# Software pipelining of the first node phase (`nodes_one`): double and quadruple buffers, reordered engine streams and an unrolled loop

A Trainium2 kernel in raw Bass, reviewed for correctness before it was run.

## The reference

~~~python
import numpy as np
import jax
import jax.numpy as jnp
def _softmax(x, axis=-1):
    return jax.nn.softmax(x, axis=axis)
def _gelu(x):
    return jax.nn.gelu(x, approximate=True)
def _silu(x):
    return jax.nn.silu(x)
def _sigmoid(x):
    return jax.nn.sigmoid(x)
def _layernorm(x, axis=-1, eps=1e-05):
    m = jnp.mean(x, axis=axis, keepdims=True)
    v = jnp.var(x, axis=axis, keepdims=True)
    return (x - m) / jnp.sqrt(v + eps)
def _scatter_add(tgt, idx, src, axis=0):
    return tgt.at[idx].add(src)
def _segment_sum(src, seg, n):
    return jax.ops.segment_sum(src, seg, n)
kernel_name = 'mk_gnn_resnorm_d2_gnn_r8_95a7a4'
def setup_inputs(seed: int=0):
    np.random.seed(seed)
    _w = jnp.asarray
    def _rec_inputs():
        import jax
        import jax.numpy as jnp
        _gk = jax.random.key(seed)
        x = -0.0003713 + 1 * jax.random.normal(jax.random.fold_in(_gk, 1), (12500, 128), jnp.float32)
        _s = jax.random.randint(jax.random.fold_in(_gk, 2), (200000,), 0, 12500, jnp.int32)
        _d = jax.random.randint(jax.random.fold_in(_gk, 3), (200000,), 0, 12500, jnp.int32)
        _loop = jnp.arange(12500, dtype=jnp.int32)
        src = jnp.concatenate([_s, _d, _loop])
        dst = jnp.concatenate([_d, _s, _loop])
        _o = jnp.argsort(dst, stable=True)
        src = src[_o]
        dst = dst[_o]
        edge_attr_64 = -7.08334e-05 + 0.999895 * jax.random.normal(jax.random.fold_in(_gk, 12), (412500, 64), jnp.float32)
        edge_weight = jax.random.uniform(jax.random.fold_in(_gk, 14), (412500,), jnp.float32, 0.0, 1)
        return (x, src, dst, edge_attr_64, edge_weight)
    x, src, dst, edge_attr_64, edge_weight = _rec_inputs()
    def _L0_gnn_setup():
        import jax, jax.numpy as jnp
        import numpy as np
        N_NODES = 12500
        N_EDGES = 200000
        EMB = 128
        key = jax.random.key(seed)
        k1, k2, k3, k4, k5, k6 = jax.random.split(key, 6)
        embeddings = jax.random.normal(k1, (N_NODES, EMB), dtype=jnp.float32)
        edge_row = jax.random.randint(k2, (N_EDGES,), 0, N_NODES, dtype=jnp.int32)
        edge_col = jax.random.randint(k3, (N_EDGES,), 0, N_NODES, dtype=jnp.int32)
        edge_val = jax.random.uniform(k4, (N_EDGES,), dtype=jnp.float32)
        W1 = jax.random.normal(k5, (EMB, EMB), dtype=jnp.float32) * (1.0 / np.sqrt(EMB))
        W2 = jax.random.normal(k6, (EMB, EMB), dtype=jnp.float32) * (1.0 / np.sqrt(EMB))
        return {'embeddings': embeddings, 'edge_row': edge_row, 'edge_col': edge_col, 'edge_val': edge_val, 'W1': W1, 'W2': W2}
    _L0_gnn_all = _L0_gnn_setup()
    _L0_gnn_in = {k: v for k, v in _L0_gnn_all.items() if k in ('W1', 'W2')}
    del _L0_gnn_all
    def _L1_gnn_setup():
        import jax, jax.numpy as jnp
        import numpy as np
        N, E, D, H, ED = (6250, 75000, 128, 8, 64)
        DH = D // H
        SCALE = DH ** (-0.5)
        key = jax.random.key(seed)
        ks = jax.random.split(key, 12)
        s = 1.0 / np.sqrt(D)
        se = 1.0 / np.sqrt(ED)
        return {'x': jax.random.normal(ks[0], (N, D), jnp.float32), 'edge_attr': jax.random.normal(ks[1], (E, ED), jnp.float32), 'Wq': jax.random.uniform(ks[2], (D, D), jnp.float32, -s, s), 'bq': jnp.zeros((D,), jnp.float32), 'Wk': jax.random.uniform(ks[3], (D, D), jnp.float32, -s, s), 'bk': jnp.zeros((D,), jnp.float32), 'Wv': jax.random.uniform(ks[4], (D, D), jnp.float32, -s, s), 'bv': jnp.zeros((D,), jnp.float32), 'We': jax.random.uniform(ks[5], (ED, D), jnp.float32, -se, se), 'be': jnp.zeros((D,), jnp.float32), 'Wo': jax.random.uniform(ks[6], (D, D), jnp.float32, -s, s), 'bo': jnp.zeros((D,), jnp.float32), 'edge_index': jax.random.randint(ks[7], (2, E), 0, N, jnp.int32)}
    _L1_gnn_all = _L1_gnn_setup()
    _L1_gnn_in = {k: v for k, v in _L1_gnn_all.items() if k in ('Wq', 'bq', 'Wk', 'bk', 'Wv', 'bv', 'We', 'be', 'Wo', 'bo')}
    del _L1_gnn_all
    return {'x': x, 'src': src, 'dst': dst, 'edge_attr_64': edge_attr_64, 'edge_weight': edge_weight, 'L0_gnn_W1': _L0_gnn_in['W1'], 'L0_gnn_W2': _L0_gnn_in['W2'], 'L1_gnn_Wq': _L1_gnn_in['Wq'], 'L1_gnn_bq': _L1_gnn_in['bq'], 'L1_gnn_Wk': _L1_gnn_in['Wk'], 'L1_gnn_bk': _L1_gnn_in['bk'], 'L1_gnn_Wv': _L1_gnn_in['Wv'], 'L1_gnn_bv': _L1_gnn_in['bv'], 'L1_gnn_We': _L1_gnn_in['We'], 'L1_gnn_be': _L1_gnn_in['be'], 'L1_gnn_Wo': _L1_gnn_in['Wo'], 'L1_gnn_bo': _L1_gnn_in['bo']}
def reference(x, src, dst, edge_attr_64, edge_weight, L0_gnn_W1, L0_gnn_W2, L1_gnn_Wq, L1_gnn_bq, L1_gnn_Wk, L1_gnn_bk, L1_gnn_Wv, L1_gnn_bv, L1_gnn_We, L1_gnn_be, L1_gnn_Wo, L1_gnn_bo):
    import jax
    import jax.numpy as jnp
    def _L0_gnn_ref(embeddings, edge_row, edge_col, edge_val, W1, W2):
        import jax, jax.numpy as jnp
        import numpy as np
        N_NODES = 12500
        N_EDGES = 200000
        EMB = 128
        gathered = embeddings[edge_col] * edge_val[:, None]
        relevant = jax.ops.segment_sum(gathered, edge_row, num_segments=N_NODES)
        non_interactive = relevant @ W1
        interactive = relevant * embeddings @ W2
        return non_interactive + interactive
    def _L1_gnn_ref(x, edge_attr, Wq, bq, Wk, bk, Wv, bv, We, be, Wo, bo, edge_index):
        import jax, jax.numpy as jnp
        import numpy as np
        N, E, D, H, ED = (6250, 75000, 128, 8, 64)
        DH = D // H
        SCALE = DH ** (-0.5)
        src, dst = (edge_index[0], edge_index[1])
        n = x.shape[0]
        q = (x @ Wq + bq).reshape(n, H, DH)
        k = (x @ Wk + bk).reshape(n, H, DH)
        v = (x @ Wv + bv).reshape(n, H, DH)
        e = (edge_attr @ We + be).reshape(-1, H, DH)
        q_dst = q[dst]
        k_src = k[src]
        logits = ((q_dst * k_src).sum(-1) + (q_dst * e).sum(-1)) * SCALE
        m = jax.ops.segment_max(logits, dst, num_segments=n)
        ex = jnp.exp(logits - m[dst])
        denom = jax.ops.segment_sum(ex, dst, num_segments=n)
        attn = ex / denom[dst]
        messages = attn[..., None] * v[src]
        out = jax.ops.segment_sum(messages, dst, num_segments=n)
        out = out.reshape(n, D)
        return out @ Wo + bo
    edge_index = jnp.stack([src, dst])
    x = _layernorm(x + _L0_gnn_ref(x, src, dst, edge_weight, L0_gnn_W1, L0_gnn_W2), axis=-1)
    x = _layernorm(x + _L1_gnn_ref(x, edge_attr_64, L1_gnn_Wq, L1_gnn_bq, L1_gnn_Wk, L1_gnn_bk, L1_gnn_Wv, L1_gnn_bv, L1_gnn_We, L1_gnn_be, L1_gnn_Wo, L1_gnn_bo, edge_index), axis=-1)
    return x
_drawn_inputs = setup_inputs
def setup_inputs(seed=0):
    import zlib
    import numpy as np
    out = dict(_drawn_inputs(seed))
    spreads = {'L1_gnn_bq': (0.0, 0.8),
     'L1_gnn_bk': (0.0, 0.8),
     'L1_gnn_bv': (0.0, 0.1),
     'L1_gnn_be': (0.0, 0.8),
     'L1_gnn_bo': (0.0, 0.1)}
    factors = {'edge_attr_64': 2.721, 'L1_gnn_We': 2.712}
    for name, (base, spread) in spreads.items():
        noise = np.random.default_rng([zlib.crc32(name.encode()), seed]).standard_normal(out[name].shape)
        drawn = base * np.exp(spread * noise) if base else spread * noise
        out[name] = jnp.asarray(drawn.astype(out[name].dtype))
    for name, factor in factors.items():
        out[name] = (out[name] * factor).astype(out[name].dtype)
    return out
~~~

## The kernel before

This version passed the check below.

Parts that the change does not touch are left out, as marked.

~~~python
from contextlib import ExitStack
import concourse.bass as bass
from concourse import mybir
F32 = mybir.dt.float32
I32 = mybir.dt.int32
BF16 = mybir.dt.bfloat16
ALU = mybir.AluOpType
ACT = mybir.ActivationFunctionType
AX_X = mybir.AxisListType.X
P = 128
G = 8
REPLICAS = 4
BIG = 1.0e30
EPS = 1.0e-5
NB = 4 * P
def load_starts(eng, regs, words, top):
    eng.load(regs, words)
    return [eng.snap(r, min_val=0, max_val=top) for r in regs]
class Step:
    def __init__(self, u, k, unroll):
        self.u, self.k, self.unroll = u, k, unroll
    def plus(self, d):
# ... lines 23 to 49 left out
def build_gnn(nc, x, src, dst, edge_attr, edge_weight, W1, W2, Wq, bq, Wk, bk, Wv, bv, We, be, Wo, bo, out):
    N, D = x.shape
    E, ED = edge_attr.shape
    H = 8
    DH = D // H
    SCALE = float(DH) ** -0.5
    assert D == P and ED == 64 and N >= NB
    NG = -(-E // (G * P))
    T = NG * G
    NC = -(-T // P)
    TP = NC * P
    PAD_DST = N + P
    FULL_ROWS = E // P
    TAIL = E - FULL_ROWS * P
    LAST = N - P
    GP = G * P
    GH = G * H
    dst_pad = nc.dram_tensor("dst_pad", (1 + TP * P + 1,), I32).ap()
    src_flat = nc.dram_tensor("src_flat", (TP * P,), F32).ap()
    rel_flat = nc.dram_tensor("rel_flat", (TP * P,), F32).ap()
    marks = nc.dram_tensor("marks", (TP, 4, P), F32).ap()
    whole = nc.dram_tensor("whole", (2, TP), F32).ap()
    src_cols = nc.dram_tensor("src_cols", (P, TP), I32).ap()
    starts = nc.dram_tensor("starts", (TP,), I32).ap()
    firsts = nc.dram_tensor("firsts", (TP,), I32).ap()
    rel_sum = [nc.dram_tensor(f"rel_sum{r}", (N + P, D), F32).ap() for r in range(REPLICAS)]
    x1_rows = nc.dram_tensor("x1_rows", (N, D), F32).ap()
    q_rows = nc.dram_tensor("q_rows", (N, D), F32).ap()
    kv_rows = nc.dram_tensor("kv_rows", (N, 2 * D), F32).ap()
    with ExitStack() as outer:
        passed = outer.enter_context(nc.semaphore("passed"))
        def keep(name, shape, dt=F32):
            return outer.enter_context(nc.sbuf_tensor(name, shape, dt))
# ... lines 83 to 91 left out
        with ExitStack() as mid:
            def sb(name, shape, dt=F32):
                return mid.enter_context(nc.sbuf_tensor(name, shape, dt))
# ... lines 95 to 100 left out
def prepare(nc, e):
    N, E, NC, TP = e["N"], e["E"], e["NC"], e["TP"]
    FULL_ROWS, TAIL, PAD_DST, LAST = e["FULL_ROWS"], e["TAIL"], e["PAD_DST"], e["LAST"]
# ... lines 104 to 109 left out
    FC = FULL_ROWS // P
    FR = FULL_ROWS - FC * P
    ZW = (N + P) * P // P // 4
    with ExitStack() as ctx:
        def sb(name, shape, dt=F32):
            return ctx.enter_context(nc.sbuf_tensor(name, shape, dt))
        def sem(name):
            return ctx.enter_context(nc.semaphore(name))
# ... lines 118 to 129 left out
        psum = [ctx.enter_context(nc.psum_tensor(f"turn{i}", [P, 512], F32)) for i in range(2)]
# ... lines 131 to 134 left out
        with nc.Block() as block:
# ... lines 136 to 141 left out
            def _(sp):
# ... lines 143 to 179 left out
                with nc.allow_non_contiguous_dma(reason="one word for each tile, once"):
                    sp.dma_start(whole[0].rearrange("(c p e) -> p c e", p=P, e=1), mark_t[:, 2, :, P - 1:P]
                                 ).then_inc(prep_stored, 16)
                    sp.dma_start(whole[1].rearrange("(c p e) -> p c e", p=P, e=1), mark_t[:, 3, :, 0:1]
                                 ).then_inc(prep_stored, 16)
                sp.wait_ge(prep_stored, 16 * (4 * REPLICAS + 10))
            @block.vector
            def _(dve):
# ... lines 188 to 197 left out
                nc.vector.tensor_scalar(later[:], iota_n[:], part[:, 0:1], None, ALU.is_ge)
                nc.vector.tensor_scalar(ident[:], iota_n[:], part[:, 0:1], None, ALU.is_equal).then_inc(const_done, 1)
                dve.wait_ge(loaded, 9 * 16)
                nc.vector.tensor_copy(srcf_t[:], src_t[:]).then_inc(vec, 1)
# ... lines 202 to 212 left out
                dve.wait_ge(copied, NC)
                nc.vector.tensor_scalar(w_t[:], nrel_t[:], -1.0, None, ALU.mult).then_inc(vec, 1)
                dve.wait_ge(vec, 8)
                nc.vector.memset(prev_t[:], 1).then_inc(vec, 1)
# ... lines 217 to 223 left out
                nc.vector.tensor_tensor_scan(flat(mark_t[:, 2]), flat(prev_t[:]), flat(mark_t[:, 0]), 0.0,
                                             ALU.mult, ALU.min).then_inc(vec, 1)
                nc.vector.tensor_tensor_scan(flat(mark_t[:, 3])[:, ::-1], flat(next_t[:])[:, ::-1],
                                             flat(mark_t[:, 1])[:, ::-1], 0.0, ALU.mult, ALU.min).then_inc(vec, 1)
            @block.tensor
            def _(pe):
                pe.wait_ge(const_done, 3)
                pe.wait_ge(vec, 4)
                for c in range(NC):
                    if c >= 2:
                        pe.wait_ge(copied, c - 1)
                    for i, a in enumerate((srcf_t, nrel_t, w_t)):
                        last = nc.tensor.transpose(psum[c % 2][:, i * P:(i + 1) * P], a[:, c, :], ident[:])
                    last.then_inc(turned, 1)
            @block.scalar
            def _(act):
                for c in range(NC):
                    act.wait_ge(turned, c + 1)
                    cols = slice(c * P, (c + 1) * P)
                    for i, a in enumerate((src_col, neg_rel, w_col)):
                        last = nc.scalar.activation(a[:, cols], psum[c % 2][:, i * P:(i + 1) * P], ACT.Copy)
                    last.then_inc(copied, 1)
        with nc.Block() as block:
            @block.vector
# ... lines 248 to 254 left out
def neighbours(nc, e):
    N, D, NG, T, GP, LAST = e["N"], e["D"], e["NG"], e["T"], e["GP"], e["LAST"]
# ... lines 257 to 259 left out
    with ExitStack() as ctx:
        def sb(name, shape, dt=F32):
            return ctx.enter_context(nc.sbuf_tensor(name, shape, dt))
        def sem(name):
            return ctx.enter_context(nc.semaphore(name))
# ... lines 265 to 276 left out
        coef_ps = [ctx.enter_context(nc.psum_tensor(f"coef_ps{i}", [P, 4, P], F32)) for i in range(2)]
        sum_ps = [ctx.enter_context(nc.psum_tensor(f"sum_ps{i}", [P, 4, P], F32)) for i in range(2)]
# ... lines 279 to 282 left out
        PER = G // REPLICAS
        with nc.Block() as block:
            @block.sync
            def _(sp):
# ... lines 287 to 289 left out
                def body(s):
                    b = s.turn(2)
                    wait(sp, masks, 2 * G * (s.g - 1))
                    sp.dma_start(src_bc[:, b, :], src_flat[bass.ds(s.g * GP, GP)].rearrange("(a e) -> a e", a=1)
                                 .to_broadcast([P, GP])).then_inc(src_in[b], 16)
                    wait_alone(sp, sum_done, 2 * (s.g - 1), passed)
                    start = load_starts(sp, regs, start_row[0:1, bass.ds(s.g * G, G)], LAST)
                    for j in range(G):
                        sp.dma_start(x_win[:, b, j, :], x[bass.ds(start[j], P), :]).then_inc(x_in[b], 16)
                steps(sp, NG, 2, 2, 1, body)
            @block.vector
            def _(dve):
                nc.vector.tensor_scalar(rel_col[:], neg_rel[:, 0:T], -1.0, None, ALU.mult).then_inc(rel_ready, 1)
                dve.wait_ge(rel_ready, 1)
                def body(s):
                    b = s.turn(2)
                    dve.wait_ge(src_in[b], s.uses(2) * 16)
                    wait(dve, coef_done, 2 * (s.g - 1))
                    wait(dve, rows, s.g)
                    for j in range(G):
                        t = bass.ds(s.g * G + j, 1)
# ... lines 311 to 314 left out
                        nc.vector.tensor_scalar(spread[:, b, j, :], iota_n[:], rel_col[:, t], w_col[:, t],
                                                ALU.is_equal, ALU.mult).then_inc(masks, 1)
                    src8 = src_col[:, bass.ds(s.g * G, G)]
                    nc.vector.tensor_scalar(to_dump[:, b, :], src8, -1.0, dump_row[:, 0:1], ALU.mult, ALU.add
# ... lines 319 to 325 left out
                    for r in range(REPLICAS):
                        wait(dve, added[r], 16 * PER * (s.g - 1))
                    nc.vector.tensor_tensor(row[:, b, :], moved[:, b, :], src8, ALU.add).then_inc(rows, 1)
                steps(dve, NG, 2, 2, 1, body)
            @block.tensor
            def _(pe):
                def body(s):
                    b = s.turn(2)
                    for k in range(2):
                        wait(pe, coef_out, 2 * s.g - 1 + k)
                        pe.wait_ge(masks, s.g * 2 * G + G * (k + 1))
                        for i in range(4):
                            j = 4 * k + i
                            last = nc.tensor.matmul(coef_ps[k][:, i, :], spread[:, b, j, :], same[:, b, j, :],
                                                    start=True, stop=True)
                        last.then_inc(coef_done, 1)
                    pe.wait_ge(x_in[b], s.uses(2) * 16 * G)
                    for k in range(2):
                        pe.wait_ge(coef_out, s.g * 2 + k + 1)
                        wait(pe, sum_out, 2 * s.g - 1 + k)
                        for i in range(4):
                            j = 4 * k + i
                            last = nc.tensor.matmul(sum_ps[k][:, i, :], coef[:, b, j, :], x_win[:, b, j, :],
                                                    start=True, stop=True)
                        last.then_inc(sum_done, 1)
                steps(pe, NG, 2, 2, 1, body)
            @block.scalar
# ... lines 353 to 368 left out
            def _(pool):
                def body(s):
                    b = s.turn(2)
                    pool.wait_ge(rows, s.g + 1)
                    for j in range(G):
                        r, before = j % REPLICAS, j // REPLICAS
                        if j % 4 == 0:
                            pool.wait_ge(sum_out, s.g * 2 + j // 4 + 1)
                        wait_alone(pool, added[r], (s.g * PER + before) * 16, passed)
                        pool.indirect_dma_start(
                            out=rel_sum[r], out_offset=bass.IndirectOffsetOnAxis(ap=row[:, b, j:j + 1], axis=0),
                            in_=sums[:, b, j, :], in_offset=None, compute_op=ALU.add,
                            bounds_check=N + P - 1).then_inc(added[r], 16)
                steps(pool, NG, 2, 2, 1, body)
                for r in range(REPLICAS):
                    pool.wait_ge(added[r], 16 * PER * NG)
class Chain:
    def __init__(self, eng, sem, per, i):
        self.eng, self.sem, self.per, self.base, self.n = eng, sem, per, i * per, 0
    def mark(self, ins):
        self.n += 1
        ins.then_inc(self.sem, 1)
    def settle(self):
        self.eng.wait_ge(self.sem, self.base + self.n)
    def link(self, ins):
        self.mark(ins)
        self.settle()
    def close(self):
        assert self.n == self.per, self.n
def layer_norm(nc, ch, i, passed, y, stats, mv, rstd, var_ready, rooted, out, done):
    for j in range(4):
        ch.mark(nc.vector.bn_stats(stats[:, j, :], y[:, j, :]))
    ch.settle()
    ch.eng.sem_inc(passed, 1)
    for j in range(4):
        ch.mark(nc.vector.bn_aggr(mv[:, j, :], stats[:, j, :]))
    ch.settle()
    nc.vector.tensor_scalar(rstd[:, 0, :], mv[:, :, 1], EPS, None, ALU.add).then_inc(var_ready, 1)
    ch.eng.wait_ge(rooted, i + 1)
    ch.link(nc.vector.reciprocal(rstd[:, 2, :], rstd[:, 1, :]))
    for j in range(4):
        nc.vector.tensor_scalar(out[:, j, :], y[:, j, :], mv[:, j, 0:1], rstd[:, 2, j:j + 1],
                                ALU.subtract, ALU.mult).then_inc(done, 1)
def node_steps(eng, N, body):
    full = N // NB
    body(0, 0)
    with eng.Fori(1, full) as i:
        body(i, i * NB)
    body(full, N - NB)
def nodes_one(nc, e):
    N, D = e["N"], e["D"]
    x, rel_sum, x1_rows, q_rows, kv_rows = e["x"], e["rel_sum"], e["x1_rows"], e["q_rows"], e["kv_rows"]
    ident = e["ident"]
    assert N % NB != 0
    with ExitStack() as ctx:
        def sb(name, shape, dt=F32):
            return ctx.enter_context(nc.sbuf_tensor(name, shape, dt))
        def ps(name):
            return ctx.enter_context(nc.psum_tensor(name, [P, 4, P], F32))
        def sem(name):
            return ctx.enter_context(nc.semaphore(name))
        w12 = sb("w12", [P, 2, D])
        wqkv = sb("wqkv", [P, 3, D])
        bias = sb("bias", [P, 4, D])
        xb = sb("xb", [P, 4, D])
        rep = sb("rep", [P, REPLICAS, 4 * D])
        pair = sb("pair", [P, 2, 4, D])
        half_sum = sb("half_sum", [P, 2, 4 * D])
        pair_t = sb("pair_t", [P, 2, 4, P])
        y = sb("y", [P, 4, D])
        stats = sb("stats", [P, 4, 6])
        mv = sb("mv", [P, 4, 2])
        rstd = sb("rstd", [P, 3, 4])
        x1 = sb("x1", [P, 4, D])
        x1_t = sb("x1_t", [P, 4, P])
        qkv = sb("qkv", [P, 4, 3, D])
        pair_ps = [ps("pair_ps0"), ps("pair_ps1")]
        y_ps, x1_ps = ps("y_ps"), ps("x1_ps")
        qkv_ps = [ps(f"qkv_ps{j}") for j in range(4)]
        w_in, bias_ready, in_x, summed, pair_turned, pair_out, y_done = (sem("n1_" + n) for n in (
            "w_in", "bias_ready", "in_x", "summed", "pair_turned", "pair_out", "y_done"))
        var_ready, rooted, x1_ready, x1_turned, x1_out, qkv_done, qkv_ready, stored, ch1 = (sem("n1_" + n) for n in (
            "var_ready", "rooted", "x1_ready", "x1_turned", "x1_out", "qkv_done", "qkv_ready", "stored", "chain"))
        CH = 2 + 1 + 4 + 4 + 1
        with nc.Block() as block:
            @block.sync
            def _(sp):
                for i, w in enumerate((e["W1"], e["W2"])):
                    sp.dma_start(w12[:, i, :], w).then_inc(w_in, 16)
                for i, w in enumerate((e["Wq"], e["Wk"], e["Wv"])):
                    sp.dma_start(wqkv[:, i, :], w).then_inc(w_in, 16)
                for i, b in enumerate((e["bq"], e["bk"], e["bv"], e["be"])):
                    sp.dma_start(bias[:, i, :], b.rearrange("(a d) -> a d", a=1).to_broadcast([P, D])
                                 ).then_inc(w_in, 16)
                def body(i, row0):
                    wait_alone(sp, x1_ready, i * 4, e["passed"])
                    rows = bass.ds(row0, NB)
                    sp.dma_start(xb[:], x[rows, :].rearrange("(p j) d -> p j d", j=4)).then_inc(in_x, 16)
                    for r in range(REPLICAS):
                        sp.dma_start(rep[:, r, :], rel_sum[r][rows, :].rearrange("(p j) d -> p (j d)", j=4)
                                     ).then_inc(in_x, 16)
                node_steps(sp, N, body)
            @block.vector
            def _(dve):
                dve.wait_ge(w_in, 9 * 16)
                nc.vector.tensor_tensor(bias[:, 1, :], bias[:, 1, :], bias[:, 3, :], ALU.add).then_inc(bias_ready, 1)
                dve.wait_ge(bias_ready, 1)
                def body(i, row0):
                    ch = Chain(dve, ch1, CH, i)
                    dve.wait_ge(in_x, (i + 1) * 16 * (1 + REPLICAS))
                    ch.mark(nc.vector.tensor_tensor(half_sum[:, 0, :], rep[:, 0, :], rep[:, 1, :], ALU.add))
                    ch.mark(nc.vector.tensor_tensor(half_sum[:, 1, :], rep[:, 2, :], rep[:, 3, :], ALU.add))
                    ch.settle()
                    wait(dve, pair_turned, i * 2)
                    nc.vector.tensor_tensor(pair[:, 0].rearrange("p j d -> p (j d)"), half_sum[:, 0, :],
                                            half_sum[:, 1, :], ALU.add).then_inc(summed, 1)
                    dve.wait_ge(summed, i * 2 + 1)
                    nc.vector.tensor_tensor(pair[:, 1], pair[:, 0], xb[:], ALU.mult).then_inc(summed, 1)
                    dve.wait_ge(y_done, i + 1)
                    ch.link(nc.vector.tensor_tensor(y[:], xb[:], y_ps[:], ALU.add))
                    wait(dve, stored, i * 48)
                    layer_norm(nc, ch, i, e["passed"], y, stats, mv, rstd, var_ready, rooted, x1, x1_ready)
                    for j in range(4):
                        dve.wait_ge(qkv_done, i * 4 + j + 1)
                        nc.vector.tensor_tensor(qkv[:, j], qkv_ps[j][:, 0:3, :], bias[:, 0:3, :], ALU.add
                                                ).then_inc(qkv_ready, 1)
                    ch.close()
                node_steps(dve, N, body)
            @block.tensor
            def _(pe):
                pe.wait_ge(w_in, 9 * 16)
                def body(i, row0):
                    for k in range(2):
                        pe.wait_ge(summed, i * 2 + k + 1)
                        wait(pe, pair_out, i * 2 - 1 + k)
                        for j in range(4):
                            last = nc.tensor.transpose(pair_ps[k][:, j, :], pair[:, k, j, :], ident[:])
                        last.then_inc(pair_turned, 1)
                    pe.wait_ge(pair_out, i * 2 + 2)
                    for j in range(4):
                        nc.tensor.matmul(y_ps[:, j, :], pair_t[:, 0, j, :], w12[:, 0, :], start=True, stop=False)
                        last = nc.tensor.matmul(y_ps[:, j, :], pair_t[:, 1, j, :], w12[:, 1, :], start=False, stop=True)
                    last.then_inc(y_done, 1)
                    pe.wait_ge(x1_ready, i * 4 + 4)
                    for j in range(4):
                        last = nc.tensor.transpose(x1_ps[:, j, :], x1[:, j, :], ident[:])
                    last.then_inc(x1_turned, 1)
                    pe.wait_ge(x1_out, i + 1)
                    for j in range(4):
                        wait(pe, qkv_ready, i * 4 - 3 + j)
                        nc.tensor.matmul(qkv_ps[j][:, 0:3, :], x1_t[:, j, :], wqkv[:], start=True, stop=True
                                         ).then_inc(qkv_done, 1)
                node_steps(pe, N, body)
            @block.scalar
            def _(act):
                def body(i, row0):
                    for k in range(2):
                        act.wait_ge(pair_turned, i * 2 + k + 1)
                        wait(act, y_done, i)
                        nc.scalar.activation(pair_t[:, k], pair_ps[k][:], ACT.Copy).then_inc(pair_out, 1)
                    act.wait_ge(var_ready, i + 1)
                    nc.scalar.activation(rstd[:, 1, :], rstd[:, 0, :], ACT.Sqrt).then_inc(rooted, 1)
                    act.wait_ge(x1_turned, i + 1)
                    wait(act, qkv_done, i * 4)
                    nc.scalar.activation(x1_t[:], x1_ps[:], ACT.Copy).then_inc(x1_out, 1)
                node_steps(act, N, body)
            @block.gpsimd
            def _(pool):
                def body(i, row0):
                    wait(pool, stored, i * 48)
                    rows = bass.ds(row0, NB)
                    wait_alone(pool, x1_ready, i * 4 + 4, e["passed"])
                    pool.dma_start(x1_rows[rows, :].rearrange("(p j) d -> p j d", j=4), x1[:]).then_inc(stored, 16)
                    wait_alone(pool, qkv_ready, i * 4 + 4, e["passed"])
                    pool.dma_start(q_rows[rows, :].rearrange("(p j) d -> p j d", j=4), qkv[:, :, 0, :]
                                   ).then_inc(stored, 16)
                    pool.dma_start(kv_rows[rows, :].rearrange("(p j) d -> p j d", j=4),
                                   qkv[:, :, 1:3, :].rearrange("p j a d -> p j (a d)")).then_inc(stored, 16)
                node_steps(pool, N, body)
                pool.wait_ge(stored, (N // NB + 1) * 48)
def attention_and_out(nc, e):
    N, D, H, DH, ED = e["N"], e["D"], e["H"], e["DH"], e["ED"]
    NG, T, GP, GH, LAST, E, SCALE = e["NG"], e["T"], e["GP"], e["GH"], e["LAST"], e["E"], e["SCALE"]
    ident, iota_n, part, neg_part, neg_rel = e["ident"], e["iota_n"], e["part"], e["neg_part"], e["neg_rel"]
    with ExitStack() as ctx:
        def sb(name, shape, dt=F32):
            return ctx.enter_context(nc.sbuf_tensor(name, shape, dt))
        def sem(name):
            return ctx.enter_context(nc.semaphore("at_" + name))
        acc = sb("acc", [P, 2, N])
        head_of = sb("head_of", [P, H])
        head_of_t = sb("head_of_t", [H, P])
        row_head = sb("row_head", [GH, H])
        row_head_t = sb("row_head_t", [H, GH])
        row_tile = sb("row_tile", [GH, G])
        attention(nc, e, locals())
        nodes_two(nc, e, acc)
def attention(nc, e, m):
    N, D, H, DH, ED = e["N"], e["D"], e["H"], e["DH"], e["ED"]
    NG, T, GP, GH, LAST, E, SCALE = e["NG"], e["T"], e["GP"], e["GH"], e["LAST"], e["E"], e["SCALE"]
    ident, iota_n, part, neg_part, neg_rel = e["ident"], e["iota_n"], e["part"], e["neg_part"], e["neg_rel"]
    acc, head_of, head_of_t = m["acc"], m["head_of"], m["head_of_t"]
    row_head, row_head_t, row_tile = m["row_head"], m["row_head_t"], m["row_tile"]
    q_rows, kv_rows, edge_attr = e["q_rows"], e["kv_rows"], e["edge_attr"]
    rel_flat, marks, whole, src_cols = e["rel_flat"], e["marks"], e["whole"], e["src_cols"]
    starts, firsts, passed = e["starts"], e["firsts"], e["passed"]
    LONG = (E - (NG - 1) * GP) // P
    SHORT = E - (NG - 1) * GP - LONG * P
    with ExitStack() as ctx:
        def sb(name, shape, dt=F32):
            return ctx.enter_context(nc.sbuf_tensor(name, shape, dt))
        def sem(name):
            return ctx.enter_context(nc.semaphore("at_" + name))
        we2 = sb("we2", [P, 2, D])
        start_row = sb("at_start_row", [1, T], I32)
        first_row = sb("first_row", [1, NG], I32)
        src_idx = sb("src_idx", [P, 3, G], I32)
        kv = sb("kv", [P, 3, G, 2 * D])
        attr = sb("attr", [P, 2, G, ED])
        attr_t = sb("attr_t", [P, G // 2, P])
        rel_bc = sb("rel_bc", [P, 2, GP])
        q_win = sb("q_win", [P, 2, G, D])
        mark = sb("mark", [GH, 2, 4, P])
        whole_row = sb("whole_row", [H, 2, 2, G])
        pick = sb("pick", [P, 2, GP])
# ... lines 594 to 611 left out
        attr_ps = ctx.enter_context(nc.psum_tensor("attr_ps", [P, G // 2, P], F32))
        ke_ps = [ctx.enter_context(nc.psum_tensor(f"ke_ps{i}", [P, 4, P], F32)) for i in range(2)]
        q_ps = [ctx.enter_context(nc.psum_tensor(f"q_ps{i}", [P, 4, P], F32)) for i in range(2)]
        misc = ctx.enter_context(nc.psum_tensor("misc_ps", [P, 512], F32))
        out_ps = [ctx.enter_context(nc.psum_tensor(f"out_ps{i}", [P, 2, 2, P], F32)) for i in range(2)]
# ... lines 617 to 637 left out
        with nc.Block() as block:
# ... lines 639 to 669 left out
            def _(pe):
                pe.wait_ge(c_b, 2)
                pe.wait_ge(const_ready, 2)
                nc.tensor.transpose(misc[0:H, 0:GH], row_head[:], ident[0:GH, 0:GH]).then_inc(head_t, 1)
                nc.tensor.transpose(misc[0:H, GH:GH + P], head_of[:], ident[:]).then_inc(head_t, 1)
            @block.scalar
            def _(act):
# ... lines 677 to 679 left out
        with nc.Block() as block:
            @block.sync
            def _(sp):
                regs = [sp.alloc_register(f"q_start{j}") for j in range(G)]
                def body(n):
                    b, b3 = n.turn(2), n.turn(3)
                    last = not n.before(NG - 1)
                    if not (isinstance(n.u, int) and n.k < 3):
                        sp.wait_ge(kv_in[b3], (n.uses(3) - 1) * 16 * G)
                    sp.dma_start(src_idx[:, b3, :], src_cols[:, bass.ds(n.g * G, G)]).then_inc(idx_in[b3], 16)
                    wait(sp, pick_dist, n.g - 1)
                    sp.dma_start(rel_bc[:, b, :], rel_flat[bass.ds(n.g * GP, GP)].rearrange("(a e) -> a e", a=1)
# ... lines 692 to 698 left out
                    else:
                        sp.dma_start(attr[:, b, :, :], edge_attr[bass.ds(n.g * GP, GP), :].rearrange(
                            "(j p) f -> p j f", p=P)).then_inc(attr_in[b], 16)
                    wait_alone(sp, q_done, 2 * (n.g - 1), passed)
                    start = load_starts(sp, regs, start_row[0:1, bass.ds(n.g * G, G)], LAST)
                    for j in range(G):
                        sp.dma_start(q_win[:, b, j, :], q_rows[bass.ds(start[j], P), :]).then_inc(q_in[b], 16)
                    wait(sp, drop_ready, n.g - 1)
                    tile = bass.ds(n.g * G, G)
# ... lines 708 to 714 left out
            def _(pool):
                def body(n):
                    b3 = n.turn(3)
                    wait_alone(pool, idx_in[b3], n.uses(3) * 16, passed)
                    wait_alone(pool, msg_ready, n.g - 2, passed)
                    for j in range(G):
                        pool.indirect_dma_start(
# ... lines 722 to 726 left out
            def _(pe):
                def turn_attr(n):
                    b = n.turn(2)
                    last = not n.before(NG - 1)
                    pe.wait_ge(attr_in[b], n.uses(2) * 16 + (16 if last else 0))
                    wait(pe, attr_out, n.g)
                    for i in range(G // 2):
                        mm = nc.tensor.transpose(attr_ps[:, i, :], attr[:, b, 2 * i:2 * i + 2, :].rearrange(
                            "p j f -> p (j f)"), ident[:])
                    mm.then_inc(attr_turned, 1)
                def q_half(n, k):
                    b = n.turn(2)
                    pe.wait_ge(pick_ready, n.g + 1)
                    pe.wait_ge(q_in[b], n.uses(2) * 16 * G)
                    wait(pe, q_out, 2 * n.g - 1 + k)
                    for i in range(4):
                        j = 4 * k + i
                        mm = nc.tensor.matmul(q_ps[k][:, i, :], q_win[:, b, j, :], pick[:, b, j * P:(j + 1) * P],
                                              start=True, stop=True)
                    mm.then_inc(q_done, 1)
                def ke_half(n, k):
                    pe.wait_ge(kv_in[n.turn(3)], n.uses(3) * 16 * G)
                    pe.wait_ge(attr_out, n.g + 1)
                    wait(pe, prod_ready, 2 * n.g - 1 + k)
                    for i in range(4):
# ... lines 752 to 754 left out
                        mm = nc.tensor.matmul(ke_ps[k][:, i, :], we2[:, j % 2, :], attr_t[:, j // 2, :],
                                              start=False, stop=True)
                    mm.then_inc(ke_done, 1)
                def logits(n):
                    wait(pe, logit_out, n.g)
                    for j in range(G):
                        if j % 4 == 0:
                            pe.wait_ge(prod_ready, 2 * n.g + 1 + j // 4)
                        mm = nc.tensor.matmul(logit_ps[:, j * H:(j + 1) * H], prod[:, j * P:(j + 1) * P], head_of[:],
                                              start=True, stop=True)
                    mm.then_inc(logit_done, 1)
                def turn_logits(n):
                    wait_alone(pe, logit_out, n.g + 1, passed)
                    nc.tensor.transpose(turned_ps, logit[:], ident[:]).then_inc(logit_turned, 1)
                def gather_ends(n):
                    wait_alone(pe, ends_ready, 2 * (n.g + 1), passed)
                    nc.tensor.matmul(ends_ps, row_head[:], ends[:], start=True, stop=True).then_inc(ends_done, 1)
                def spread_carry(n):
                    wait_alone(pe, carry_ready, 3 * (n.g + 1), passed)
                    nc.tensor.matmul(flow_ps, row_head_t[:], carry[:, n.turn(2), :], start=True, stop=True
                                     ).then_inc(flow_done, 1)
                def turn_peak(c):
                    wait_alone(pe, peak_ready, c.g + 1, passed)
                    nc.tensor.transpose(peak_ps, peak[:], ident[0:GH, 0:GH])
                    wait_alone(pe, drop_ready, c.g + 1, passed)
                    nc.tensor.matmul(drop_ps, head_of_t[:], drop[:], start=True, stop=True).then_inc(peak_turned, 1)
                def body(c):
                    n = c.plus(1)
# ... lines 783 to 795 left out
                    for p2 in range(G // 2):
                        wait(pe, summed, c.g * G + 2 * p2 - 2)
                        for i in range(2):
                            j = 2 * p2 + i
                            nc.tensor.matmul(out_ps[p2 % 2][:, i, 0, :], msg[:, j, :], put[:, c.turn(2), j, :], start=True,
                                             stop=True)
                            mm = nc.tensor.matmul(out_ps[p2 % 2][:, i, 1, :], weight[:, j, :], put[:, c.turn(2), j, :],
                                                  start=True, stop=True)
                        mm.then_inc(out_done, 1)
                        if more and p2 == 0:
                            turn_logits(n)
# ... lines 807 to 822 left out
            def _(dve):
                regs = [dve.alloc_register(f"window{j}") for j in range(G)]
                first_reg = [dve.alloc_register("first_node")]
                def prod_half(n, k):
# ... lines 827 to 830 left out
                    nc.vector.tensor_tensor(prod[:, cols], ke_ps[k][:].rearrange("p i e -> p (i e)"), q_edge[:, cols],
                                            ALU.mult).then_inc(prod_ready, 1)
                def scan_forward(c):
                    b = c.turn(2)
                    dve.wait_ge(logit_turned, c.g + 1)
                    dve.wait_ge(mark_in[b], c.uses(2) * 32)
                    nc.vector.tensor_tensor_scan(fwd[:], mark[:, b, 0, :], turned_ps, -BIG, ALU.add, ALU.max
                                                 ).then_inc(scan, 1)
                def scan_back(c):
                    b = c.turn(2)
                    dve.wait_ge(scan, c.g * 3 + 1)
                    nc.vector.tensor_tensor_scan(both[:, ::-1], mark[:, b, 1, ::-1], fwd[:, ::-1], -BIG,
                                                 ALU.add, ALU.max).then_inc(scan, 1)
                    nc.vector.tensor_copy(carry[:, b, 0:1], carry[:, 1 - b, G:G + 1]).then_inc(scan, 1)
                def place_ends(c):
# ... lines 846 to 850 left out
                def carry_over(c):
                    b = c.turn(2)
                    dve.wait_ge(ends_done, c.g + 1)
                    nc.vector.tensor_tensor_scan(carry[:, b, 1:G + 1], whole_row[:, b, 0, :], ends_ps[:, 0:G],
                                                 carry[:, b, 0:1], ALU.add, ALU.max).then_inc(carry_ready, 1)
                    nc.vector.tensor_tensor_scan(carry[:, b, G + 1:2 * G + 1][:, ::-1], whole_row[:, b, 1, ::-1],
                                                 ends_ps[:, G:2 * G][:, ::-1], -BIG, ALU.add, ALU.max
                                                 ).then_inc(carry_ready, 1)
                    nc.vector.memset(carry[:, b, 2 * G + 1:2 * G + 2], -BIG).then_inc(carry_ready, 1)
                def row_inflow(c):
                    dve.wait_ge(flow_done, c.g + 1)
                    nc.vector.tensor_tensor_reduce(
                        out=scrap[:, 0:G], in0=flow_ps[:, 0:G], in1=row_tile[:], scale=1.0, scalar=0.0,
                        op0=ALU.mult, op1=ALU.add, accum_out=inflow[:, 0:1]).then_inc(peak_chain, 1)
                    nc.vector.tensor_tensor_reduce(
                        out=scrap[:, G:2 * G], in0=flow_ps[:, G + 2:2 * G + 2], in1=row_tile[:], scale=1.0,
                        scalar=0.0, op0=ALU.mult, op1=ALU.add, accum_out=inflow[:, 1:2]).then_inc(peak_chain, 1)
                def row_peaks(c):
                    b = c.turn(2)
                    dve.wait_ge(peak_chain, c.g * 3 + 2)
                    nc.vector.scalar_tensor_tensor(out=peak_a[:], in0=mark[:, b, 2, :], scalar=inflow[:, 0:1],
                                                   in1=both[:], op0=ALU.add, op1=ALU.max).then_inc(peak_chain, 1)
                    dve.wait_ge(peak_chain, c.g * 3 + 3)
                    nc.vector.scalar_tensor_tensor(out=peak[:], in0=mark[:, b, 3, :], scalar=inflow[:, 1:2],
                                                   in1=peak_a[:], op0=ALU.add, op1=ALU.max).then_inc(peak_ready, 1)
                    dve.wait_ge(peak_ready, c.g + 1)
                    nc.vector.scalar_tensor_tensor(
# ... lines 878 to 976 left out
def nodes_two(nc, e, acc):
    N, D, x1_rows, out = e["N"], e["D"], e["x1_rows"], e["out"]
    with ExitStack() as ctx:
        def sb(name, shape, dt=F32):
            return ctx.enter_context(nc.sbuf_tensor("n2_" + name, shape, dt))
        def sem(name):
            return ctx.enter_context(nc.semaphore("n2_" + name))
# ... lines 984 to 994 left out
        y_ps = ctx.enter_context(nc.psum_tensor("n2_y_ps", [P, 4, P], F32))
        w_in, in_x, att_ready, y_done, y_read, var_ready, rooted, res_ready, stored, chain = (sem(n) for n in (
            "w_in", "in_x", "att_ready", "y_done", "y_read", "var_ready", "rooted", "res_ready", "stored", "chain"))
        CH = 1 + 1 + 4 + 4 + 1
# ... lines 999 to 1053 left out
_INS = ["x", "src", "dst", "edge_attr_64", "edge_weight", "L0_gnn_W1", "L0_gnn_W2", "L1_gnn_Wq", "L1_gnn_bq",
        "L1_gnn_Wk", "L1_gnn_bk", "L1_gnn_Wv", "L1_gnn_bv", "L1_gnn_We", "L1_gnn_be", "L1_gnn_Wo", "L1_gnn_bo"]
def kernel(**inputs):
# ... lines 1057 to 1061 left out
    for name in _INS:
        a = np.ascontiguousarray(inputs[name])
        arrays[f"in_{name}"] = a
        args.append(nc.dram_tensor(f"in_{name}", a.shape, mybir.dt.from_np(a.dtype), kind="ExternalInput").ap())
    out = nc.dram_tensor("out", inputs["x"].shape, F32, kind="ExternalOutput").ap()
# ... lines 1067 to 1070 left out
~~~

## The change

The first node phase ran each block of 512 nodes nearly end to end, with single buffers between load, replica sum, transposes, matmuls, layer norm, QKV and store. The change runs the replica sum, pair transposes and W1/W2 matmuls two blocks ahead of the layer norm and QKV work. It uses two slots for `rep`, `pair`, `y`, `x1`, `qkv` and `y_ps`, and four slots for `xb`. The loop moves to the `steps` helper with unroll 4, and the load and store semaphores are split per slot, so loads, tensor work and stores of neighbouring blocks overlap.

~~~diff
--- before.py
+++ after.py
@@ -417,40 +417,47 @@
     body(full, N - NB)
 def nodes_one(nc, e):
     N, D = e["N"], e["D"]
     x, rel_sum, x1_rows, q_rows, kv_rows = e["x"], e["rel_sum"], e["x1_rows"], e["q_rows"], e["kv_rows"]
-    ident = e["ident"]
+    ident, passed = e["ident"], e["passed"]
     assert N % NB != 0
+    NK = N // NB + 1
+    UNROLL = 4
+    TAIL = (NK - UNROLL) % UNROLL + UNROLL
     with ExitStack() as ctx:
         def sb(name, shape, dt=F32):
             return ctx.enter_context(nc.sbuf_tensor(name, shape, dt))
         def ps(name):
             return ctx.enter_context(nc.psum_tensor(name, [P, 4, P], F32))
         def sem(name):
-            return ctx.enter_context(nc.semaphore(name))
+            return ctx.enter_context(nc.semaphore("n1_" + name))
         w12 = sb("w12", [P, 2, D])
         wqkv = sb("wqkv", [P, 3, D])
         bias = sb("bias", [P, 4, D])
-        xb = sb("xb", [P, 4, D])
-        rep = sb("rep", [P, REPLICAS, 4 * D])
-        pair = sb("pair", [P, 2, 4, D])
+        xb = sb("xb", [P, 4, 4, D])
+        rep = sb("rep", [P, 2, REPLICAS, 4 * D])
+        pair = sb("pair", [P, 2, 2, 4, D])
         half_sum = sb("half_sum", [P, 2, 4 * D])
         pair_t = sb("pair_t", [P, 2, 4, P])
-        y = sb("y", [P, 4, D])
+        y = sb("y", [P, 2, 4, D])
         stats = sb("stats", [P, 4, 6])
         mv = sb("mv", [P, 4, 2])
         rstd = sb("rstd", [P, 3, 4])
-        x1 = sb("x1", [P, 4, D])
+        x1 = sb("x1", [P, 2, 4, D])
         x1_t = sb("x1_t", [P, 4, P])
-        qkv = sb("qkv", [P, 4, 3, D])
+        qkv = sb("qkv", [P, 2, 4, 3, D])
         pair_ps = [ps("pair_ps0"), ps("pair_ps1")]
-        y_ps, x1_ps = ps("y_ps"), ps("x1_ps")
-        qkv_ps = [ps(f"qkv_ps{j}") for j in range(4)]
-        w_in, bias_ready, in_x, summed, pair_turned, pair_out, y_done = (sem("n1_" + n) for n in (
-            "w_in", "bias_ready", "in_x", "summed", "pair_turned", "pair_out", "y_done"))
-        var_ready, rooted, x1_ready, x1_turned, x1_out, qkv_done, qkv_ready, stored, ch1 = (sem("n1_" + n) for n in (
-            "var_ready", "rooted", "x1_ready", "x1_turned", "x1_out", "qkv_done", "qkv_ready", "stored", "chain"))
-        CH = 2 + 1 + 4 + 4 + 1
+        y_ps = [ps("y_ps0"), ps("y_ps1")]
+        x1_ps = ps("x1_ps")
+        qkv_ps = [ps(f"qkv_ps{j}") for j in range(2)]
+        in_x, stored = [sem(f"in_x{i}") for i in range(4)], [sem(f"stored{i}") for i in range(2)]
+        w_in, bias_ready, halved, summed, pair_turned, pair_out, y_done, y_ready = (sem(n) for n in (
+            "w_in", "bias_ready", "halved", "summed", "pair_turned", "pair_out", "y_done", "y_ready"))
+        var_ready, rooted, x1_ready, x1_turned, x1_out, qkv_done, qkv_ready, ch1 = (sem(n) for n in (
+            "var_ready", "rooted", "x1_ready", "x1_turned", "x1_out", "qkv_done", "qkv_ready", "chain"))
+        CH = 4 + 4 + 1
+        def nodes_of(s):
+            return bass.ds(s.g * NB if s.before(NK - 1) else N - NB, NB)
         with nc.Block() as block:
             @block.sync
             def _(sp):
                 for i, w in enumerate((e["W1"], e["W2"])):
@@ -459,94 +466,133 @@
                     sp.dma_start(wqkv[:, i, :], w).then_inc(w_in, 16)
                 for i, b in enumerate((e["bq"], e["bk"], e["bv"], e["be"])):
                     sp.dma_start(bias[:, i, :], b.rearrange("(a d) -> a d", a=1).to_broadcast([P, D])
                                  ).then_inc(w_in, 16)
-                def body(i, row0):
-                    wait_alone(sp, x1_ready, i * 4, e["passed"])
-                    rows = bass.ds(row0, NB)
-                    sp.dma_start(xb[:], x[rows, :].rearrange("(p j) d -> p j d", j=4)).then_inc(in_x, 16)
+                def body(s):
+                    b, b4 = s.turn(2), s.turn(4)
+                    wait_alone(sp, halved, 2 * (s.g - 1), passed)
+                    rows = nodes_of(s)
                     for r in range(REPLICAS):
-                        sp.dma_start(rep[:, r, :], rel_sum[r][rows, :].rearrange("(p j) d -> p (j d)", j=4)
-                                     ).then_inc(in_x, 16)
-                node_steps(sp, N, body)
+                        sp.dma_start(rep[:, b, r, :], rel_sum[r][rows, :].rearrange("(p j) d -> p (j d)", j=4)
+                                     ).then_inc(in_x[b4], 16)
+                    sp.dma_start(xb[:, b4], x[rows, :].rearrange("(p j) d -> p j d", j=4)).then_inc(in_x[b4], 16)
+                steps(sp, NK, UNROLL, UNROLL, TAIL, body)
             @block.vector
             def _(dve):
                 dve.wait_ge(w_in, 9 * 16)
                 nc.vector.tensor_tensor(bias[:, 1, :], bias[:, 1, :], bias[:, 3, :], ALU.add).then_inc(bias_ready, 1)
                 dve.wait_ge(bias_ready, 1)
-                def body(i, row0):
-                    ch = Chain(dve, ch1, CH, i)
-                    dve.wait_ge(in_x, (i + 1) * 16 * (1 + REPLICAS))
-                    ch.mark(nc.vector.tensor_tensor(half_sum[:, 0, :], rep[:, 0, :], rep[:, 1, :], ALU.add))
-                    ch.mark(nc.vector.tensor_tensor(half_sum[:, 1, :], rep[:, 2, :], rep[:, 3, :], ALU.add))
-                    ch.settle()
-                    wait(dve, pair_turned, i * 2)
-                    nc.vector.tensor_tensor(pair[:, 0].rearrange("p j d -> p (j d)"), half_sum[:, 0, :],
+                def sum_replicas(s):
+                    b, b4 = s.turn(2), s.turn(4)
+                    dve.wait_ge(in_x[b4], s.uses(4) * 16 * (1 + REPLICAS))
+                    nc.vector.tensor_tensor(half_sum[:, 0, :], rep[:, b, 0, :], rep[:, b, 1, :], ALU.add
+                                            ).then_inc(halved, 1)
+                    nc.vector.tensor_tensor(half_sum[:, 1, :], rep[:, b, 2, :], rep[:, b, 3, :], ALU.add
+                                            ).then_inc(halved, 1)
+                    dve.wait_ge(halved, 2 * (s.g + 1))
+                    wait(dve, pair_turned, 2 * (s.g - 1))
+                    nc.vector.tensor_tensor(pair[:, b, 0].rearrange("p j d -> p (j d)"), half_sum[:, 0, :],
                                             half_sum[:, 1, :], ALU.add).then_inc(summed, 1)
-                    dve.wait_ge(summed, i * 2 + 1)
-                    nc.vector.tensor_tensor(pair[:, 1], pair[:, 0], xb[:], ALU.mult).then_inc(summed, 1)
-                    dve.wait_ge(y_done, i + 1)
-                    ch.link(nc.vector.tensor_tensor(y[:], xb[:], y_ps[:], ALU.add))
-                    wait(dve, stored, i * 48)
-                    layer_norm(nc, ch, i, e["passed"], y, stats, mv, rstd, var_ready, rooted, x1, x1_ready)
+                    dve.wait_ge(summed, 2 * s.g + 1)
+                    nc.vector.tensor_tensor(pair[:, b, 1], pair[:, b, 0], xb[:, b4], ALU.mult).then_inc(summed, 1)
+                def normed(s):
+                    b, b4 = s.turn(2), s.turn(4)
+                    ch = Chain(dve, ch1, CH, s.g)
+                    dve.wait_ge(y_done, s.g + 1)
+                    nc.vector.tensor_tensor(y[:, b], xb[:, b4], y_ps[b][:], ALU.add).then_inc(y_ready, 1)
+                    dve.wait_ge(y_ready, s.g + 1)
+                    wait(dve, stored[b], (s.uses(2) - 1) * 48)
+                    layer_norm(nc, ch, s.g, passed, y[:, b], stats, mv, rstd, var_ready, rooted, x1[:, b], x1_ready)
+                    ch.close()
+                def add_bias(s):
+                    b = s.turn(2)
                     for j in range(4):
-                        dve.wait_ge(qkv_done, i * 4 + j + 1)
-                        nc.vector.tensor_tensor(qkv[:, j], qkv_ps[j][:, 0:3, :], bias[:, 0:3, :], ALU.add
+                        dve.wait_ge(qkv_done, s.g * 4 + j + 1)
+                        nc.vector.tensor_tensor(qkv[:, b, j], qkv_ps[j % 2][:, 0:3, :], bias[:, 0:3, :], ALU.add
                                                 ).then_inc(qkv_ready, 1)
-                    ch.close()
-                node_steps(dve, N, body)
+                def body(s):
+                    normed(s)
+                    if s.before(NK - 2):
+                        sum_replicas(s.plus(2))
+                    add_bias(s)
+                sum_replicas(Step(0, 0, UNROLL))
+                sum_replicas(Step(0, 1, UNROLL))
+                steps(dve, NK, UNROLL, UNROLL, TAIL, body)
             @block.tensor
             def _(pe):
                 pe.wait_ge(w_in, 9 * 16)
-                def body(i, row0):
+                def turn_pair(s):
                     for k in range(2):
-                        pe.wait_ge(summed, i * 2 + k + 1)
-                        wait(pe, pair_out, i * 2 - 1 + k)
+                        pe.wait_ge(summed, s.g * 2 + k + 1)
+                        wait(pe, pair_out, s.g * 2 - 1 + k)
                         for j in range(4):
-                            last = nc.tensor.transpose(pair_ps[k][:, j, :], pair[:, k, j, :], ident[:])
-                        last.then_inc(pair_turned, 1)
-                    pe.wait_ge(pair_out, i * 2 + 2)
+                            mm = nc.tensor.transpose(pair_ps[k][:, j, :], pair[:, s.turn(2), k, j, :], ident[:])
+                        mm.then_inc(pair_turned, 1)
+                def through_w12(s):
+                    b = s.turn(2)
+                    pe.wait_ge(pair_out, s.g * 2 + 2)
+                    wait(pe, y_ready, s.g - 1)
                     for j in range(4):
-                        nc.tensor.matmul(y_ps[:, j, :], pair_t[:, 0, j, :], w12[:, 0, :], start=True, stop=False)
-                        last = nc.tensor.matmul(y_ps[:, j, :], pair_t[:, 1, j, :], w12[:, 1, :], start=False, stop=True)
-                    last.then_inc(y_done, 1)
-                    pe.wait_ge(x1_ready, i * 4 + 4)
+                        nc.tensor.matmul(y_ps[b][:, j, :], pair_t[:, 0, j, :], w12[:, 0, :], start=True, stop=False)
+                        mm = nc.tensor.matmul(y_ps[b][:, j, :], pair_t[:, 1, j, :], w12[:, 1, :], start=False, stop=True)
+                    mm.then_inc(y_done, 1)
+                def turn_x1(s):
+                    pe.wait_ge(x1_ready, s.g * 4 + 4)
                     for j in range(4):
-                        last = nc.tensor.transpose(x1_ps[:, j, :], x1[:, j, :], ident[:])
-                    last.then_inc(x1_turned, 1)
-                    pe.wait_ge(x1_out, i + 1)
+                        mm = nc.tensor.transpose(x1_ps[:, j, :], x1[:, s.turn(2), j, :], ident[:])
+                    mm.then_inc(x1_turned, 1)
+                def through_qkv(s):
+                    pe.wait_ge(x1_out, s.g + 1)
                     for j in range(4):
-                        wait(pe, qkv_ready, i * 4 - 3 + j)
-                        nc.tensor.matmul(qkv_ps[j][:, 0:3, :], x1_t[:, j, :], wqkv[:], start=True, stop=True
+                        wait(pe, qkv_ready, s.g * 4 + j - 1)
+                        nc.tensor.matmul(qkv_ps[j % 2][:, 0:3, :], x1_t[:, j, :], wqkv[:], start=True, stop=True
                                          ).then_inc(qkv_done, 1)
-                node_steps(pe, N, body)
+                def body(s):
+                    turn_x1(s)
+                    if s.before(NK - 2):
+                        turn_pair(s.plus(2))
+                    through_qkv(s)
+                    if s.before(NK - 2):
+                        through_w12(s.plus(2))
+                for k in range(2):
+                    turn_pair(Step(0, k, UNROLL))
+                    through_w12(Step(0, k, UNROLL))
+                steps(pe, NK, UNROLL, UNROLL, TAIL, body)
             @block.scalar
             def _(act):
-                def body(i, row0):
+                def pair_copy(s):
                     for k in range(2):
-                        act.wait_ge(pair_turned, i * 2 + k + 1)
-                        wait(act, y_done, i)
+                        act.wait_ge(pair_turned, s.g * 2 + k + 1)
+                        wait(act, y_done, s.g)
                         nc.scalar.activation(pair_t[:, k], pair_ps[k][:], ACT.Copy).then_inc(pair_out, 1)
-                    act.wait_ge(var_ready, i + 1)
+                def body(s):
+                    act.wait_ge(var_ready, s.g + 1)
                     nc.scalar.activation(rstd[:, 1, :], rstd[:, 0, :], ACT.Sqrt).then_inc(rooted, 1)
-                    act.wait_ge(x1_turned, i + 1)
-                    wait(act, qkv_done, i * 4)
+                    act.wait_ge(x1_turned, s.g + 1)
+                    wait(act, qkv_done, s.g * 4)
                     nc.scalar.activation(x1_t[:], x1_ps[:], ACT.Copy).then_inc(x1_out, 1)
-                node_steps(act, N, body)
+                    if s.before(NK - 2):
+                        pair_copy(s.plus(2))
+                pair_copy(Step(0, 0, UNROLL))
+                pair_copy(Step(0, 1, UNROLL))
+                steps(act, NK, UNROLL, UNROLL, TAIL, body)
             @block.gpsimd
             def _(pool):
-                def body(i, row0):
-                    wait(pool, stored, i * 48)
-                    rows = bass.ds(row0, NB)
-                    wait_alone(pool, x1_ready, i * 4 + 4, e["passed"])
-                    pool.dma_start(x1_rows[rows, :].rearrange("(p j) d -> p j d", j=4), x1[:]).then_inc(stored, 16)
-                    wait_alone(pool, qkv_ready, i * 4 + 4, e["passed"])
-                    pool.dma_start(q_rows[rows, :].rearrange("(p j) d -> p j d", j=4), qkv[:, :, 0, :]
-                                   ).then_inc(stored, 16)
+                def body(s):
+                    b = s.turn(2)
+                    rows = nodes_of(s)
+                    if not s.before(NK - 1):
+                        pool.wait_ge(stored[1 - b], (NK - 1) // 2 * 48)
+                    wait_alone(pool, x1_ready, s.g * 4 + 4, passed)
+                    pool.dma_start(x1_rows[rows, :].rearrange("(p j) d -> p j d", j=4), x1[:, b]).then_inc(stored[b], 16)
+                    wait_alone(pool, qkv_ready, s.g * 4 + 4, passed)
+                    pool.dma_start(q_rows[rows, :].rearrange("(p j) d -> p j d", j=4), qkv[:, b, :, 0, :]
+                                   ).then_inc(stored[b], 16)
                     pool.dma_start(kv_rows[rows, :].rearrange("(p j) d -> p j d", j=4),
-                                   qkv[:, :, 1:3, :].rearrange("p j a d -> p j (a d)")).then_inc(stored, 16)
-                node_steps(pool, N, body)
-                pool.wait_ge(stored, (N // NB + 1) * 48)
+                                   qkv[:, b, :, 1:3, :].rearrange("p j a d -> p j (a d)")).then_inc(stored[b], 16)
+                steps(pool, NK, UNROLL, UNROLL, TAIL, body)
+                for b in range(2):
+                    pool.wait_ge(stored[b], (NK + 1 - b) // 2 * 48)
 def attention_and_out(nc, e):
     N, D, H, DH, ED = e["N"], e["D"], e["H"], e["DH"], e["ED"]
     NG, T, GP, GH, LAST, E, SCALE = e["NG"], e["T"], e["GP"], e["GH"], e["LAST"], e["E"], e["SCALE"]
     ident, iota_n, part, neg_part, neg_rel = e["ident"], e["iota_n"], e["part"], e["neg_part"], e["neg_rel"]
~~~

## The check

The check is the build for the chip, then a run in the instruction-level simulator with its race detector on. The run must end, and the outputs must be finite and agree with the reference within bounds. The ways it can end:

A. it passes
B. a data race: two accesses to the same memory (SBUF, PSUM or DRAM) that nothing orders, a PSUM bank conflict among them
C. a semaphore race: a wait that different increments can meet, or an increment or clear that is not ordered with a wait and can change what the wait sees
D. deadlock or hang: instructions wait on each other for ever, whether the build finds the cycle, the simulator stops, or the run times out
E. NaN or inf turns up in an output or on the way
F. wrong values: finite, but they differ from the reference by more than the check allows
G. a read of memory that was never written or still holds another tile's data, or an access out of bounds
H. the build refuses the kernel: no space, an operand or instruction that the hardware rules do not allow, or a check of the builder such as low-precision accumulation
I. the chip stops the program with an error

## The review, before the run

`Step`, `steps` and `wait` are only partly shown. Their uses in `neighbours` and `attention` fix their meaning: `uses(n)` is g//n+1, `before` is true inside the runtime loop, and non-positive constant waits are skipped.

**Trips.** N=12500 gives NK=25 and TAIL=(21%4)+4=5. The head is g=0..3, the loop is g=4..19 (four trips of four), and the tail is g=20..24. The lookahead guard `s.before(NK - 2)` stops after g=22, so steps 2..24 are prepared once each and 0 and 1 come from the prologues. The last row window is 11988..12499.

**`xb`, the riskiest buffer.** It has four slots, yet SP waits only on `halved >= 2*(g-1)`, which is the replica sum of step g-2. DVE runs that sum in body(g-4), after `normed(g-4)`, whose add was confirmed by `dve.wait_ge(y_ready, s.g + 1)`. The other reader is the multiply of step g-4. It is covered because `normed(g-4)` waits on `y_done`, which follows `pair_out`, `pair_turned` and `summed`. For g=4 the wait is 6, met only after body(0) has normalised step 0. Safe.

**`rep` and `half_sum`.** Slot g%2 was last read at g-2, exactly what `halved` covers. The single `half_sum` is rewritten only after `dve.wait_ge(summed, 2*s.g + 1)` confirmed its reader.

**`in_x`.** Five DMAs give 80 per use, and the wait is `uses(4)*80`. Step g+4 is issued after step g+2 has been summed, so its increments cannot meet step g's wait.

**`pair`, `pair_ps`, `pair_t`.**
- `pair_turned >= 2*(g-1)` covers both transposes of g-2.
- `pair_out >= 2g-1+k` covers the previous copy of bank k.
- `y_done >= g` protects `pair_t` from an early overwrite.

**`y_ps` and `y`.** PE's `wait(pe, y_ready, s.g - 1)` covers the read by step g-2. The two accumulating matmuls per column slice are adjacent, so a later start flag in the same bank clears only finished groups, consistent with the Trainium skill's page on PSUM.

**Layer norm scratch.** `mv` and `rstd` stay single. `y_done(g+1)` alone would not prove the final reads of step g finished, since `through_w12(g+1)` now runs earlier. `add_bias(g)` closes this: `qkv_done` follows `turn_x1(g)`, which waits `x1_ready >= 4g+4`. `CH` is 4+4+1=9, matching the marks now that the `y` add has its own semaphore.

**`qkv_ps`.** Now two banks. The earlier user of bank j%2 has index 4g+j-2, so `qkv_ready >= 4g+j-1` is exact across step boundaries. `x1_ps` and `x1_t` are guarded by `x1_out` and `qkv_done`. Seven banks are used in total.

**Stores.** `stored[b]` gains 48 per use. DVE waits (g//2)*48 before rewriting `x1[b]`, and `qkv[b]` follows in order. Rows 11988..12287 are written by both g=23 and g=24. `pool.wait_ge(stored[1 - b], (NK - 1) // 2 * 48)` waits for 576, all twelve odd steps, before the overlap. The final waits are 13*48 and 12*48, both correct.

**Deadlock.** In body(g), DVE runs norm(g), sum(g+2), bias(g). PE runs x1(g), pair(g+2), QKV(g), W12(g+2). ACT runs sqrt(g), x1 copy(g), pair copy(g+2). Each wait among these three streams points to an earlier body or to earlier work of the same one, and SP's loads of step g wait only for sum(g-2). QKV's third matmul needs bias add 0, which needs only the first matmul. The prologue interleaves PE as pair(0), W12(0), pair(1), W12(1), matching ACT's `y_done >= 1` before copy(1). No cycle.

**Build and numerics.** The phase needs about 67 KiB per partition, far below the later phase's 100 KiB `acc` alone. Arithmetic and operand order are unchanged. Slices such as `y[:, b]` keep the [P, 4, D] form that `layer_norm` indexes. Both halves of `pair_t` and all read PSUM columns are written first.

Least trust: the `xb` reuse, ordered only indirectly through `halved`, and the unseen helper handling of `plus(2)` past the unroll. `attention` already uses `plus(1)` the same way.

Chances: A 90%, B 3%, C 2%, D 2%, E 0.5%, F 1%, G 0.5%, H 1%, I 0%.

Forecast: A.

## The result

The version passed the check. It also gave the right result on a Trainium2 chip.

## Which parts matter

Each of these was run through the same check:

- the change without its part at lines 463 to 470 (from `def body(i, row0):`) of the kernel before: was refused by the build ("AssertionError: in_.size() = 65536, out.size() = 262144 in_.shape = (128, 4, 128), out.shape = (128, 4, 4, 128) /   line 461, in nodes_one: @block.sync /   line 477, in _: node_steps(sp, N, body)")

## Why

The build and the race-detected run passed, and a Trainium2 run gave the right result. The lines below explain why; no run tests them one by one.

**`xb`, four slots.** SP reloads slot g%4 after `wait_alone(sp, halved, 2 * (s.g - 1), passed)`, which names the replica sum of step g-2 and not the readers of `xb`. It still suffices. DVE runs that sum in body(g-4), after `normed(g-4)`, whose add is confirmed by `dve.wait_ge(y_ready, s.g + 1)`. The multiply of step g-4 finished earlier, since `y_done` follows it through `summed`, `pair_turned` and `pair_out`. Four is the least count this wait supports. With three slots, step g would overwrite the block of step g-3 while body(g-3) may still have to read it, which is a race (not run).

**`rep`.** Its two slots are covered directly: `halved >= 2(g-1)` says that step g-2 has been summed.

**`qkv_ps`, four banks down to two.** The wait moved from `i * 4 - 3 + j` to `s.g * 4 + j - 1`. The earlier user of bank j%2 has index 4g+j-2, so the new count is exact. The old offset would have let PE overwrite a bank before its bias add had read it (not run).

**`y_ps`.** PE rewrites a slot after `wait(pe, y_ready, s.g - 1)`, which covers the add of step g-2.

**Single layer-norm scratch.** `mv`, `rstd` and `stats` keep one slot. `add_bias(g)` waits on `qkv_done`, which follows `pe.wait_ge(x1_ready, s.g * 4 + 4)`. All four final reads of step g are therefore over before `normed(g+1)`.

**Order of stages.** DVE runs norm(g), sum(g+2), bias(g). PE runs x1(g), pair(g+2), QKV(g), W12(g+2). If `add_bias(s)` stood before the sum, DVE would wait there for `qkv_done`. PE would stand at the earlier `turn_pair(s.plus(2))`, waiting for `summed` from a sum placed after that bias. Neither could move (not run).

**Overlapping rows.** Step 23 stores rows 11776..12287 and step 24 stores 11988..12499. `pool.wait_ge(stored[1 - b], (NK - 1) // 2 * 48)` waits for 576, the twelve odd steps. Without it, two stores to the same DRAM rows would have nothing between them (not run).

**`x1` and `qkv`.** `wait(dve, stored[b], (s.uses(2) - 1) * 48)` covers all three stores of step g-2, and DVE order carries it to `qkv`.

**What the runs settle.** The one run with a part left out kept the old SP body, and the build refused it: 65536 elements from `x` against 262144 in the whole of `xb`. It shows that the load must address one slot. It says nothing about any wait. The bodies of `steps`, `Step.plus` and `wait` are not printed, so their meaning is inferred from their uses. Whether the change is faster is not shown.

## On a chip

The chip run gave the right result, so little stays open. The Trainium skill's page "PSUM — Partial Sum Buffer" says that two engines in one bank and quadrant at once raise an error and can spoil data; here the semaphores in the code keep PE, ScalarE and VectorE apart on each reused bank. How many chip runs were made is not stated.

## The review in hindsight

The review forecast A, and that was the result. The deciding step was to follow the `xb` reuse through program order instead of through the semaphore's name: "DVE runs that sum in body(g-4), after `normed(g-4)`, whose add was confirmed by `dve.wait_ge(y_ready, s.g + 1)`." The wait is on `halved`, which looks like the wrong semaphore for a buffer that the layer norm's input add reads later, and the order of calls in the DVE body closes that gap.

It also looked past `y_done` for the single layer-norm scratch and found a sufficient link in `add_bias`, and it counted 576 for the overlapping tail store.

Two small flaws did not touch the forecast. The size "100 KiB `acc`" is 100,000 bytes, about 98 KiB. "No cycle" was argued from each wait pointing backwards, but the review did not say that it hangs on the sum standing before the bias in the DVE body.

## What to carry to other kernels

When a phase is pipelined by a fixed lookahead, list every reader of each buffer and count slots against the last reader, not against the one the wait is named after. A wait on an early stage can cover a late reader through program order on one engine, but only for a certain slot count and call order. When the number of banks changes, recompute the offset in each reuse wait. Compare the stage order of all engine streams, since in-order streams with waits on each other can close a cycle.
